# A change to a kernel

A Trainium2 kernel in raw Bass. Each change is traced through the code before it is run; then its result is given, and at the end why.

## The inputs

The reference program's inputs, by name, type and shape:

~~~text
x: float32 [4, 256, 256]
ctx_512: float32 [4, 256, 64]
g_xattn: float32 [1]
g_ffn: float32 [1]
L0_xattn_W: float32 [1, 128]
L0_xattn_b: float32 [1]
L0_ffn_w_router: float32 [256, 32]
L0_ffn_corr_bias: float32 [32]
L0_ffn_gate_w: float32 [32, 256, 176]
L0_ffn_up_w: float32 [32, 256, 176]
L0_ffn_down_w: float32 [32, 176, 256]
L0_ffn_sh_gate_w: float32 [256, 352]
L0_ffn_sh_up_w: float32 [256, 352]
L0_ffn_sh_down_w: float32 [352, 256]
~~~

## The kernel

This version passes the check below. Parts that the changes do not touch are left out, as marked.

~~~python
from contextlib import ExitStack
import concourse.bass as bass
from concourse import mybir
F32 = mybir.dt.float32
BF16 = mybir.dt.bfloat16
I32 = mybir.dt.int32
ALU = mybir.AluOpType
ACT = mybir.ActivationFunctionType
P = 128
P_ASEM = 0.6
EPS = 1e-5
TOPK = 6
GROUPS = 8
TOPK_GROUPS = 4
RING = 4
# ... lines 16 to 18 left out
def gated_xattn_moe(nc, x, ctx, g_xattn, g_ffn, w_adj, b_adj, w_router, corr_bias, gate_w, up_w, down_w,
                    sh_gate_w, sh_up_w, sh_down_w, out):
    B, N, H = x.shape
    D = ctx.shape[2]
    E, _, M = gate_w.shape
    T = B * N
    J = T // P
    HALVES = N // P
    K = H // P
    M2 = M - P
    SH = sh_gate_w.shape[1] // M
# ... lines 30 to 42 stand in the diff
            return stack.enter_context(nc.sbuf_tensor(name, shape, dt))
        def bank(name):
            return stack.enter_context(nc.psum_tensor(name, [P, 512], F32))
        def sem(name):
            return stack.enter_context(nc.semaphore(name))
        rows_dram = nc.dram_tensor("rows_dram", [IDLE + P, ROW], F32, kind="Internal").ap()
        sums_dram = [nc.dram_tensor(f"sum{i}_dram", [T + P, H], F32, kind="Internal").ap() for i in range(SUMS)]
        wgu = sb("wgu", [P, E, K, 2 * M])
        wd0 = sb("wd0", [P, E, H])
        wd1 = sb("wd1", [M2, E, H])
        sgu = sb("sgu", [P, SH, K, 2 * M])
        sd0 = sb("sd0", [P, SH, H])
        sd1 = sb("sd1", [M2, SH, H])
        xs = sb("xs", [P, J, H])
        rows = sb("rows", [P, J, ROW])
        xn = rows[:, :, 0:H]
        comb = rows[:, :, H:H + E]
        xnT = sb("xnT", [P, K, T])
        ctxT = xnT[0:D, 0, :]
        ident = sb("ident", [P, P])
        before = sb("before", [P, P], BF16)
        ones = sb("ones", [P, P], BF16)
        pad_rows = sb("pad_rows", [P, ROW])
# ... lines 66 to 68 left out
        part_f = sb("part_f", [P, 1])
        wij = sb("wij", [D, 2])
        wj_wide = sb("wj_wide", [D, P])
        badj = sb("badj", [P, 1])
        gates = sb("gates", [P, 2])
        tg = sb("tg", [P, 2])
        kx = sb("kx", [P, 2])
        cb = sb("cb", [P, E])
        wr = sb("wr", [P, K, E])
# ... lines 78 to 83 stand in the diff
        sib = sb("sib", [P, J])
        scores = sb("scores", [P, J, E])
        gkey = sb("gkey", [P, J, GROUPS + 8 - TOPK_GROUPS])
        gmark = sb("gmark", [P, J, GROUPS + 8 - TOPK_GROUPS])
        best = sb("best", [P, J, 8])
        key = sb("key", [P, J, E + 8 - TOPK])
        mark = sb("mark", [P, J, E + 8 - TOPK])
        chosen = sb("chosen", [P, J, E])
        chosen_b = sb("chosen_b", [P, J, E], BF16)
# ... lines 93 to 100 left out
        tile_of = sb("tile_of", [P, 2])
        used = sb("used", [P, 1])
        tiles = sb("tiles", [2, P], I32)
        pad_at = sb("pad_at", [1, E], I32)
        idx = sb("idx", [P, RING], I32)
        wt = sb("wt", [P, RING])
        sg = sb("sg", [P, 2, M])
        h = sb("h", [P, 2, M])
        hT = sb("hT", [P, 2, 2, P])
        y = sb("y", [P, RING, H])
# ... lines 111 to 131 stand in the diff
        s_pool = sem("s_pool")
        s_table = sem("s_table")
# ... lines 134 to 140 stand in the diff
        s_gu, s_silu, s_h, s_hT, s_hTc, s_y, s_yc = (sem(n) for n in
            ("s_gu", "s_silu", "s_h", "s_hT", "s_hTc", "s_y", "s_yc"))
        s_xT, s_xTc, s_wt, s_idx = sem("s_xT"), sem("s_xTc"), sem("s_wt"), sem("s_idx")
# ... lines 144 to 150 stand in the diff
        block = stack.enter_context(nc.Block())
        def load_experts(eng, half):
            for e in range(half * FIRST, (half + 1) * FIRST, 4):
                for w, cols in ((gate_w, slice(0, M)), (up_w, slice(M, 2 * M))):
                    eng.dma_start(wgu[:, e:e + 4, :, cols].rearrange("p e k m -> p (e k) m"),
                                  w[e:e + 4].rearrange("e (k p) m -> p (e k) m", p=P)).then_inc(s_expw[half], 16)
                eng.dma_start(wd0[:, e:e + 4, :], down_w[e:e + 4, 0:P, :].rearrange("e p c -> p e c")).then_inc(s_expw[half], 16)
                eng.dma_start(wd1[:, e:e + 4, :], down_w[e:e + 4, P:M, :].rearrange("e p c -> p e c")).then_inc(s_expw[half], 16)
        @block.sync
        def _(sp):
# ... lines 161 to 167 stand in the diff
                sp.dma_start(sgu[:, s, :, 0:M], sh_gate_w[:, cols].rearrange("(k p) m -> p k m", p=P)).then_inc(s_shw, 16)
                sp.dma_start(sgu[:, s, :, M:2 * M], sh_up_w[:, cols].rearrange("(k p) m -> p k m", p=P)).then_inc(s_shw, 16)
                sp.dma_start(sd0[:, s, :], sh_down_w[s * M:s * M + P, :]).then_inc(s_shw, 16)
                sp.dma_start(sd1[:, s, :], sh_down_w[s * M + P:(s + 1) * M, :]).then_inc(s_shw, 16)
            load_experts(sp, 0)
            load_experts(sp, 1)
# ... lines 174 to 180 stand in the diff
            sp.wait_ge(s_pads, 16 * (E + 1))
            sp.wait_ge(s_scat, 16 * J * TOPK)
            sp.wait_ge(s_tiles, 1)
# ... lines 184 to 204 stand in the diff
                             xs[:, b * HALVES:(b + 1) * HALVES, :]).then_inc(s_out, 16)
            sp.wait_ge(s_out, 16 * B)
        @block.gpsimd
        def _(pool):
            made = [0]
            def chain(ins):
                made[0] += 1
                ins.then_inc(s_pool, 1)
                pool.wait_ge(s_pool, made[0])
            chain(pool.memset(ident[:, :], 0.0))
            pool.affine_select(out=ident[:, :], in_=ident[:, :], compare_op=ALU.not_equal, fill=1.0,
                               base=0, pattern=[[-1, P]], channel_multiplier=1).then_inc(s_const, 1)
            pool.memset(power[:, :], -0.5)
            pool.memset(ones[:, :], 1.0).then_inc(s_const, 1)
            chain(pool.memset(before[:, :], 0.0))
            chain(pool.affine_select(out=before[:, :], in_=before[:, :], compare_op=ALU.is_ge, fill=1.0,
                                     base=0, pattern=[[-1, P]], channel_multiplier=1))
            pool.iota(part_i[:, :], pattern=[[0, 1]], base=0, channel_multiplier=1)
            chain(pool.iota(region_i[:, :], pattern=[[REGION, E]], base=1, channel_multiplier=0))
            pool.tensor_copy(region[:, :], region_i[:, :])
            pool.tensor_copy(part_f[:, :], part_i[:, :])
            pool.iota(rows[:, :, H + E:ROW].bitcast(I32).rearrange("p j o -> p (j o)"), pattern=[[P, J]], base=0,
                      channel_multiplier=1).then_inc(s_const, 1)
# ... lines 228 to 239 stand in the diff
                    pool.indirect_dma_start(rows_dram[:, :], bass.IndirectOffsetOnAxis(ap=row_i[:, j, k:k + 1], axis=0),
                                            rows[:, j, :], None).then_inc(s_scat, 16)
# ... lines 242 to 252 stand in the diff
                pool.wait_ge(s_yc, t + (J + 1))
                pool.sem_inc(s_go, 1)
                pool.indirect_dma_start(sums_dram[s % SUMS][:, :], bass.IndirectOffsetOnAxis(ap=idx[:, s:s + 1], axis=0),
# ... lines 256 to 264 stand in the diff
                act.dma_start(wij[:, c:c + 1], w_adj[:, c * D:(c + 1) * D].rearrange("o d -> d o")).then_inc(s_small, 16)
# ... lines 266 to 273 stand in the diff
            for c in range(2):
                act.wait_ge(s_ctxT, c + 1)
# ... lines 276 to 303 stand in the diff
                                     ACT.Copy).then_inc(s_xTc, 1)
            def scale_y(t, s, reused, i):
                act.wait_ge(s_y, t + (J + 1))
                act.wait_ge(s_wt, t + 1)
                if reused:
# ... lines 309 to 330 stand in the diff
            pe.wait_ge(s_ctx, 16)
            for j in range(J):
# ... lines 333 to 349 stand in the diff
                        pe.wait_ge(s_xnTc, j - 3)
# ... lines 351 to 367 stand in the diff
                mine = chosen_b[:, b * GROUP:(b + 1) * GROUP, :]
                place = pos_banks[b][:, 0:GROUP * E]
                nc.tensor.matmul(place, before[:, :], mine.rearrange("p j e -> p (j e)"), start=True, stop=False)
                for j in range(b * GROUP):
                    nc.tensor.matmul(place.rearrange("p (j e) -> p j e", e=E), ones[:, :],
                                     chosen_b[:, j:j + 1, :].to_broadcast([P, GROUP, E]), start=False, stop=False)
                for d in range(1, GROUP):
                    ins = nc.tensor.matmul(pos_banks[b][:, d * E:GROUP * E], ones[:, :],
# ... lines 376 to 387 stand in the diff
                ins.then_inc(s_gu, 1)
            def turn_h(n, par):
                pe.wait_ge(s_h, n + 1)
# ... lines 391 to 413 stand in the diff
                    ins = nc.tensor.transpose(pX[par][:, k * P:(k + 1) * P], xg[:, s, k * P:(k + 1) * P], ident[:, :])
                ins.then_inc(s_xT, 1)
            def routed_gate_up(t, par, e):
                pe.wait_ge(s_xTc, t + 1)
                gate_up(None, par, lambda k: xT[:, par, k, :], lambda k: wgu[:, bass.ds(e, 1), k, :])
            pe.wait_ge(s_expw[0], 16 * FIRST)
# ... lines 420 to 451 stand in the diff
            V = nc.vector
            def link(ins):
# ... lines 454 to 496 stand in the diff
                    ins = V.max(best[:, j, :], keys[:, j, 0:n])
                link(ins)
                link(V.memset(best[:, js.start:js.stop, top:8], ABSENT))
                for j in js:
# ... lines 501 to 507 stand in the diff
                link(V.tensor_tensor(sfc[:, g, :], scores[:, g, :],
                                     cb[:, :].unsqueeze(1).to_broadcast([P, GROUP, E]), ALU.add))
                four = sfc[:, g, :].rearrange("p j (g e) -> p (j g) e", e=PER)
                a, c, d, f = (pair[:, i, g.start * GROUPS:g.stop * GROUPS] for i in range(4))
                V.tensor_tensor(a, four[:, :, 0], four[:, :, 1], ALU.max)
                V.tensor_tensor(c, four[:, :, 0], four[:, :, 1], ALU.min)
                V.tensor_tensor(d, four[:, :, 2], four[:, :, 3], ALU.max)
                link(V.tensor_tensor(f, four[:, :, 2], four[:, :, 3], ALU.min))
# ... lines 516 to 519 left out
                link(V.tensor_tensor(gkey[:, g, 0:GROUPS], a.rearrange("p (j g) -> p j g", g=GROUPS),
                                     c.rearrange("p (j g) -> p j g", g=GROUPS), ALU.add))
                choose(js, gmark, gkey, GROUPS, TOPK_GROUPS)
                link(V.tensor_scalar(gmark[:, g, 0:GROUPS], gmark[:, g, 0:GROUPS], CHOSEN, BARRED, ALU.is_lt, ALU.mult))
                for j in js:
                    ins = V.tensor_tensor(key[:, j, 0:E].rearrange("p (g e) -> p g e", e=PER),
                                          sfc[:, j, :].rearrange("p (g e) -> p g e", e=PER),
                                          gmark[:, j, 0:GROUPS].unsqueeze(2).to_broadcast([P, GROUPS, PER]), ALU.add)
                link(ins)
                choose(js, mark, key, E, TOPK)
                V.tensor_scalar(chosen_b[:, g, :], mark[:, g, 0:E], CHOSEN, None, ALU.is_equal).then_inc(s_chosen, 1)
# ... lines 531 to 536 stand in the diff
                link(V.tensor_tensor(mark[:, g, 0:E], mark[:, g, 0:E], chosen[:, g, :], ALU.mult))
                for j in js:
# ... lines 539 to 548 stand in the diff
            link(V.tensor_tensor_scan(tend[:, :], ntile[:, :], zero_e[:, :], 0.0, ALU.add, ALU.add))
            link(V.tensor_tensor(tbase[:, :], tend[:, :], ntile[:, :], ALU.subtract))
            link(V.tensor_scalar(past[:, :], tend[:, :], part_f[:, 0:1], None, ALU.is_le))
            link(V.tensor_scalar(cur[:, :], tbase[:, :], part_f[:, 0:1], None, ALU.is_le))
            link(V.tensor_tensor(cur[:, :], cur[:, :], past[:, :], ALU.subtract))
            link(V.reduce_sum(used[:, :], cur[:, :], axis=mybir.AxisListType.X))
            link(V.reduce_sum(tile_of[:, 0:1], past[:, :], axis=mybir.AxisListType.X))
            link(V.tensor_scalar(tile_of[:, 0:1], tile_of[:, 0:1], float(E - 1), None, ALU.min))
            link(V.scalar_tensor_tensor(tbase[:, :], tbase[:, :], -float(P), region[:, :], op0=ALU.mult, op1=ALU.add))
            link(V.tensor_tensor(cur[:, :], cur[:, :], tbase[:, :], ALU.mult))
            link(V.reduce_sum(tile_of[:, 1:2], cur[:, :], axis=mybir.AxisListType.X))
            link(V.tensor_scalar(part_f[:, :], part_f[:, :], float(P), -float(IDLE + 1), ALU.mult, ALU.add))
# ... lines 561 to 588 stand in the diff
                V.tensor_copy(wt[:, s:s + 1], xg[:, s, bass.ds(e + H, 1)]).then_inc(s_wt, 1)
# ... lines 590 to 620 stand in the diff
def kernel(**inputs):
    import numpy as _np
    import concourse.bacc as _bacc
    from concourse import mybir as _mybir
    from concourse.bass_utils import run_bass_kernel_spmd as _run
    nc = _bacc.Bacc("TRN2", target_bir_lowering=False, num_devices=1)
    arrays, args = {}, []
    for name in _INS:
# ... lines 629 to 631 left out
    for i, (shape, dtype) in enumerate(_OUTS):
# ... lines 633 to 638 left out
~~~

## The check

Each version is built for the chip and then run in the instruction-level simulator with its race detector on. The run must end, and the outputs must be finite and agree with the reference within bounds. A version can fail by a data race, a semaphore race, a deadlock, NaN or inf, wrong values, a read of memory that it has not written, or a refusal by the build. The simulator fills memory that was never written with NaN and refuses most reads of bytes that still belong to an earlier tile. The race detector takes semaphore waits and drains, with what follows from them, as order. Queue order serves between TensorE's matmuls and transposes, except in the row-tile case below; on another engine it does not order a compute instruction's write after an earlier compute instruction's read, whatever the distance. It also counts as data races, when nothing orders them, two engines on one PSUM bank and 32-partition quadrant, reads included; two matmuls from different row tiles of one tiling mode into one bank and quadrant; and two Pool instructions in which different Q7 cores both read or both write the same 16 partitions, the cores being counted from each operand's start partition. A wait on an engine's compute instruction covers its earlier compute instructions. Most reads of SBUF or PSUM bytes last written under another tensor's name are refused, padding included.

## Change 1, to the kernel above

~~~diff
--- before.py
+++ after.py
@@ -30,13 +30,15 @@
     PER = E // GROUPS
     PAIRS = T * TOPK
     TILES = (PAIRS - E) // P + E
-    TILES += -TILES % RING
+    FULL, REST = TILES // RING, TILES % RING
     ROW = H + E + 1
     REGION = T + P
     IDLE = E * REGION
     GROUP = J // B
-    SUMS = 4
+    SUMS = 2
     FIRST = E // 2
+    ACT_PADS = J
+    TABLE_TURN = 8
     UNITS = J * SH
     with ExitStack() as stack:
         def sb(name, shape, dt=F32):
@@ -78,6 +80,7 @@
         stats = sb("stats", [P, J, 6])
         mv = sb("mv", [P, J, 2])
         rstd = sb("rstd", [P, J])
+        rstd2 = sb("rstd2", [P, J])
         power = sb("power", [P, J])
         xa = sb("xa", [P, J])
         xc = sb("xc", [P, J])
@@ -111,21 +114,24 @@
         rows_flat = rows[:, :, :].rearrange("p j c -> p (j c)")
         xg = rows_flat[:, 0:RING * ROW].rearrange("p (s c) -> p s c", s=RING)
         xT = rows_flat[:, RING * ROW:RING * ROW + 2 * H].rearrange("p (s k t) -> p s k t", s=2, k=K)
-        wide = [xnT[:, :, :].rearrange("p k t -> p (k t)")] + [
-            wgu[:, a:a + 3, :, :].rearrange("p e k m -> p (e k m)")[:, 0:J * H] for a in (0, 3)]
-        sums = [rows_flat[:, 0:J * H].rearrange("p (j c) -> p j c", c=H)] + [w.rearrange("p (j c) -> p j c", c=H) for w in wide]
+        sums = [w.rearrange("p (j c) -> p j c", c=H) for w in
+                (rows_flat[:, 0:J * H], xnT[:, :, :].rearrange("p k t -> p (k t)"))]
         ctx_sb = y[:, 0:2, :].rearrange("p a (b d) -> p (a b) d", d=D)
         sig = y[:, 0:4, :]
         sfc = y[:, 0, :].rearrange("p (j e) -> p j e", e=E)
+        scoresT = hT[0:E, :, :, :].rearrange("p a k t -> p (a k t)")[:, 0:GROUP * P]
         pair = chosen[:, :, :].rearrange("p j e -> p (j e)").rearrange("p (a b) -> p a b", a=4)
         pX = [bank(f"pX{i}") for i in range(2)]
         pG = [bank(f"pG{i}") for i in range(2)]
         pH = [bank(f"pH{i}") for i in range(2)]
         pY = [bank(f"pY{i}") for i in range(2)]
-        xn_banks = [pX[0], pX[1], pY[0], pY[1]]
-        pos_banks = [pG[0], pG[1], pG[0], pG[1]]
-        count_bank, table_bank = pH[0], pH[1]
-        s_x, s_ctx, s_small, s_wr = sem("s_x"), sem("s_ctx"), sem("s_small"), sem("s_wr")
+        sj_banks = [pG[0], pG[1], pY[0], pY[1]]
+        xn_banks = [pX[0], pX[1], pG[0], pG[1]]
+        si_bank, logit_bank, score_bank = pH[0], pH[0], pH[1]
+        pos_banks = [pX[0], pX[1], pX[0], pX[1]]
+        count_bank, table_bank = pX[0], pX[1]
+        s_xin = [sem(f"s_xin{b}") for b in range(B)]
+        s_ctx, s_small, s_cb, s_wr = sem("s_ctx"), sem("s_small"), sem("s_cb"), sem("s_wr")
         s_shw, s_expw = sem("s_shw"), [sem("s_expw0"), sem("s_expw1")]
         s_const, s_clear = sem("s_const"), sem("s_clear")
         s_dve = sem("s_dve")
@@ -134,7 +140,8 @@
         s_tanh, s_ctxT, s_ctxTc, s_wide, s_sj, s_sib = (sem(n) for n in
             ("s_tanh", "s_ctxT", "s_ctxTc", "s_wide", "s_sj", "s_sib"))
         s_var, s_rstd, s_sig, s_x1 = sem("s_var"), sem("s_rstd"), sem("s_sig"), sem("s_x1")
-        s_xn, s_xnT, s_xnTc, s_logit, s_score = (sem(n) for n in ("s_xn", "s_xnT", "s_xnTc", "s_logit", "s_score"))
+        s_xn, s_xnT, s_xnTc, s_logit, s_scoreT, s_scored, s_score = (sem(n) for n in
+            ("s_xn", "s_xnT", "s_xnTc", "s_logit", "s_scoreT", "s_scored", "s_score"))
         s_chosen, s_pos, s_count, s_slot, s_tile_of, s_tableT, s_tiles, s_pad_at = (sem(n) for n in
             ("s_chosen", "s_pos", "s_count", "s_slot", "s_tile_of", "s_tableT", "s_tiles", "s_pad_at"))
         s_pads, s_scat = sem("s_pads"), sem("s_scat")
@@ -144,7 +151,7 @@
         s_go = sem("s_go")
         s_load = [sem(f"s_load{i}") for i in range(RING)]
         s_add = [sem(f"s_add{i}") for i in range(RING)]
-        s_sums = [sem(f"s_sums{b}") for b in range(B)]
+        s_sums = [[sem(f"s_sum{i}_{b}") for b in range(B)] for i in range(SUMS)]
         s_fin, s_out = sem("s_fin"), sem("s_out")
         x_rows = x.rearrange("b (h p) c -> p (b h) c", p=P)
         out_rows = out.rearrange("b (h p) c -> p (b h) c", p=P)
@@ -161,7 +168,7 @@
             sp.dma_start(ctx_sb, ctx.rearrange("b (h p) d -> p (b h) d", p=P)).then_inc(s_ctx, 16)
             for b in range(B):
                 sp.dma_start(xs[:, b * HALVES:(b + 1) * HALVES, :],
-                             x_rows[:, b * HALVES:(b + 1) * HALVES, :]).then_inc(s_x, 16)
+                             x_rows[:, b * HALVES:(b + 1) * HALVES, :]).then_inc(s_xin[b], 16)
             sp.dma_start(wr[:, :, :], w_router.rearrange("(k p) e -> p k e", p=P)).then_inc(s_wr, 16)
             for s in range(SH):
                 cols = slice(s * M, (s + 1) * M)
@@ -174,7 +181,7 @@
             sp.wait_ge(s_const, 4)
             sp.dma_start(rows_dram[IDLE:IDLE + P, :], pad_rows[:, :]).then_inc(s_pads, 16)
             sp.wait_ge(s_pad_at, 1)
-            with sp.Fori(0, E // 4) as q:
+            with sp.Fori(0, (E - ACT_PADS) // 4) as q:
                 for i in range(4):
                     at = sp.value_load(pad_at[0:1, bass.ds(q * 4 + i, 1)], min_val=0, max_val=IDLE - P)
                     sp.dma_start(rows_dram[bass.ds(at, P), :], pad_rows[:, :]).then_inc(s_pads, 16)
@@ -184,21 +191,26 @@
             def load(t, s):
                 at = sp.value_load(tiles[1:2, bass.ds(t, 1)], min_val=0, max_val=IDLE)
                 sp.dma_start(xg[:, s, :], rows_dram[bass.ds(at, P), :]).then_inc(s_load[s], 16)
+            def reload(i, s):
+                t = i * RING + s
+                sp.wait_ge(s_xT, t - (RING - 1))
+                sp.wait_ge(s_wt, t - (RING - 1))
+                sp.wait_ge(s_idx, t - (RING - 1))
+                load(t, s)
             for s in range(RING):
                 load(s, s)
-            with sp.Fori(1, TILES // RING) as i:
+            with sp.Fori(1, FULL) as i:
                 for s in range(RING):
-                    t = i * RING + s
-                    sp.wait_ge(s_xT, t - (RING - 1))
-                    sp.wait_ge(s_wt, t - (RING - 1))
-                    sp.wait_ge(s_idx, t - (RING - 1))
-                    load(t, s)
-            for s in range(RING):
-                sp.wait_ge(s_add[s], 16 * (TILES // RING))
-            for b in range(B):
-                js = slice(b * HALVES, (b + 1) * HALVES)
-                for i, into in enumerate(sums):
-                    sp.dma_start(into[:, js, :], sums_dram[i][0:T, :].rearrange("(j p) c -> p j c", p=P)[:, js, :]).then_inc(s_sums[b], 16)
+                    reload(i, s)
+            for s in range(REST):
+                reload(FULL, s)
+            for i in ((TILES - 2) % SUMS, (TILES - 1) % SUMS):
+                for s in range(i, RING, SUMS):
+                    sp.wait_ge(s_add[s], 16 * (FULL + (s < REST)))
+                for b in range(B):
+                    js = slice(b * HALVES, (b + 1) * HALVES)
+                    sp.dma_start(sums[i][:, js, :],
+                                 sums_dram[i][0:T, :].rearrange("(j p) c -> p j c", p=P)[:, js, :]).then_inc(s_sums[i][b], 16)
             for b in range(B):
                 sp.wait_ge(s_fin, b + 1)
                 sp.dma_start(out_rows[:, b * HALVES:(b + 1) * HALVES, :],
@@ -228,12 +240,15 @@
             chain(pool.memset(pad_rows[:, :], 0.0))
             chain(pool.iota(pad_rows[:, H + E:ROW].bitcast(I32), pattern=[[0, 1]], base=T, channel_multiplier=1))
             pool.sem_inc(s_const, 1)
+            pool.wait_ge(s_var, 1)
+            pool.tensor_tensor(out=rstd[:, :], in0=rstd[:, :], in1=power[:, :], op=ALU.pow).then_inc(s_rstd, 1)
+            for b in range(B):
+                g = slice(b * GROUP, (b + 1) * GROUP)
+                pool.wait_ge(s_var, b + 2)
+                pool.tensor_tensor(out=rstd2[:, g], in0=rstd2[:, g], in1=power[:, g], op=ALU.pow).then_inc(s_rstd, 1)
             for i in range(SUMS):
                 pool.dma_start(sums_dram[i].rearrange("(j p) c -> p j c", p=P),
                                pad_rows[:, 0:H].unsqueeze(1).to_broadcast([P, J + 1, H])).then_inc(s_clear, 16)
-            for n in range(2):
-                pool.wait_ge(s_var, n + 1)
-                pool.tensor_tensor(out=rstd[:, :], in0=rstd[:, :], in1=power[:, :], op=ALU.pow).then_inc(s_rstd, 1)
             for j in range(J):
                 pool.wait_ge(s_slot, j // GROUP + 1)
                 for k in range(TOPK):
@@ -242,11 +257,9 @@
             pool.wait_ge(s_clear, 16 * SUMS)
             def turn(i, s, first=False):
                 t = i * RING + s
-                if first:
-                    pool.wait_ge(s_load[s], 16)
-                else:
-                    pool.wait_ge(s_load[s], 16 * i + 16)
-                    pool.wait_ge(s_add[s], 16 * i)
+                pool.wait_ge(s_load[s], 16 * i + 16)
+                if not first or s >= SUMS:
+                    pool.wait_ge(s_add[(s - SUMS) % RING], 16 * i + (16 if s >= SUMS else 0))
                 pool.sem_inc(s_go, 1)
                 pool.tensor_copy(idx[:, s:s + 1], xg[:, s, H + E:ROW].bitcast(I32)).then_inc(s_idx, 1)
                 pool.wait_ge(s_idx, t + 1)
@@ -256,9 +269,11 @@
                                         y[:, s, :], None, compute_op=ALU.add).then_inc(s_add[s], 16)
             for s in range(RING):
                 turn(0, s, first=True)
-            with pool.Fori(1, TILES // RING) as i:
+            with pool.Fori(1, FULL) as i:
                 for s in range(RING):
                     turn(i, s)
+            for s in range(REST):
+                turn(FULL, s)
         @block.scalar
         def _(act):
             for c in range(2):
@@ -266,8 +281,8 @@
             act.dma_start(gates[:, 0:1], g_xattn.partition_broadcast(P)).then_inc(s_small, 16)
             act.dma_start(gates[:, 1:2], g_ffn.partition_broadcast(P)).then_inc(s_small, 16)
             act.dma_start(badj[:, :], b_adj.partition_broadcast(P)).then_inc(s_small, 16)
-            act.dma_start(cb[:, :], corr_bias.partition_broadcast(P)).then_inc(s_small, 16)
-            act.wait_ge(s_small, 96)
+            act.dma_start(cb[:, :], corr_bias.partition_broadcast(P)).then_inc(s_cb, 16)
+            act.wait_ge(s_small, 80)
             nc.scalar.activation(tg[:, :], gates[:, :], ACT.Sigmoid).then_inc(s_table, 1)
             act.wait_ge(s_table, 1)
             nc.scalar.activation(tg[:, :], gates[:, :], ACT.Tanh).then_inc(s_tanh, 1)
@@ -276,28 +291,35 @@
                 nc.scalar.activation(ctxT[:, c * 512:(c + 1) * 512], pX[c][0:D, :], ACT.Copy).then_inc(s_ctxTc, 1)
             act.wait_ge(s_sib, 1)
             for j in range(J):
-                b = j // HALVES
-                if j == 0:
-                    act.wait_ge(s_sj, B + 1)
+                nc.scalar.activation(xs[:, j, :], xs[:, j, :], ACT.Identity, scale=xa[:, j:j + 1],
+                                     bias=xc[:, j:j + 1]).then_inc(s_sig, 1)
+                if j % HALVES == 0:
+                    act.wait_ge(s_sj, j // HALVES + 2)
                 if j >= 4:
                     act.wait_ge(s_x1, j - 3)
-                nc.scalar.activation(sig[:, j % 4, :], pG[b // 2][:, (b % 2) * N:(b % 2 + 1) * N], ACT.Sigmoid,
+                nc.scalar.activation(sig[:, j % 4, :], sj_banks[j // HALVES][:, 0:N], ACT.Sigmoid,
                                      bias=sib[:, j:j + 1]).then_inc(s_sig, 1)
-            for j in range(0, J):
-                act.wait_ge(s_xnT, j + 1)
-                nc.scalar.activation(xnT[:, :, j * P:(j + 1) * P],
-                                     xn_banks[j % 4][:, 0:K * P].rearrange("p (k t) -> p k t", k=K),
-                                     ACT.Copy).then_inc(s_xnTc, 1)
-                if j % GROUP == GROUP - 1:
-                    b = j // GROUP
-                    act.wait_ge(s_logit, b + 1)
-                    nc.scalar.activation(scores[:, b * GROUP:(b + 1) * GROUP, :].rearrange("p j e -> p (j e)"),
-                                         pH[b % 2][:, 0:GROUP * E], ACT.Sigmoid).then_inc(s_score, 1)
+            for b in range(B):
+                for j in range(b * GROUP, (b + 1) * GROUP):
+                    act.wait_ge(s_xnT, j + 1)
+                    nc.scalar.activation(xnT[:, :, j * P:(j + 1) * P],
+                                         xn_banks[j % 4][:, 0:K * P].rearrange("p (k t) -> p k t", k=K),
+                                         ACT.Copy).then_inc(s_xnTc, 1)
+                act.wait_ge(s_logit, b + 1)
+                nc.scalar.activation(scoresT[:, :], logit_bank[0:E, 0:GROUP * P], ACT.Sigmoid).then_inc(s_scoreT, 1)
+                act.wait_ge(s_scored, b + 1)
+                nc.scalar.activation(scores[:, b * GROUP:(b + 1) * GROUP, :].rearrange("p j e -> p (j e)"),
+                                     score_bank[:, 0:GROUP * E], ACT.Copy).then_inc(s_score, 1)
             def silu(n, par):
                 act.wait_ge(s_gu, n + 1)
                 nc.scalar.activation(sg[:, par, :], pG[par][:, 0:M], ACT.Silu).then_inc(s_silu, 1)
             for n in range(UNITS):
                 silu(n, n % 2)
+                if n >= UNITS - ACT_PADS:
+                    e = E - UNITS + n
+                    act.wait_ge(s_pad_at, 1)
+                    at = act.value_load(pad_at[0:1, e:e + 1], min_val=0, max_val=IDLE - P)
+                    act.dma_start(rows_dram[bass.ds(at, P), :], pad_rows[:, :]).then_inc(s_pads, 16)
             def copy_xT(t, par):
                 act.wait_ge(s_xT, t + 1)
                 nc.scalar.activation(xT[:, par, :, :].rearrange("p k t -> p (k t)"), pX[par][:, 0:K * P],
@@ -309,22 +331,28 @@
                     act.wait_ge(s_add[s], i * 16)
                 nc.scalar.activation(y[:, s, :], pY[s % 2][:, 0:H], ACT.Copy, scale=wt[:, s:s + 1]).then_inc(s_yc, 1)
             copy_xT(0, 0)
+            copy_xT(1, 1)
             silu(UNITS, 0)
-            copy_xT(1, 1)
-            def turn(i, s, left, reused=True):
+            def turn(i, s, left=RING, first=False):
                 t = i * RING + s
+                if left > 2:
+                    copy_xT(t + 2, s % 2)
                 if left > 1:
                     silu(t + (UNITS + 1), (s + 1) % 2)
-                if left > 2:
-                    copy_xT(t + 2, s % 2)
-                scale_y(t, s, reused, i)
+                if s:
+                    scale_y(t - 1, s - 1, not first, i)
+                elif not first:
+                    scale_y(t - 1, RING - 1, i > 1 if isinstance(i, int) else True, i - 1)
             for s in range(RING):
-                turn(0, s, TILES, reused=False)
-            with act.Fori(1, TILES // RING - 1) as i:
+                turn(0, s, first=True)
+            for s in range(RING):
+                turn(1, s)
+            with act.Fori(2, FULL) as i:
                 for s in range(RING):
-                    turn(i, s, TILES)
-            for s in range(RING):
-                turn(TILES // RING - 1, s, RING - s)
+                    turn(i, s)
+            for s in range(REST):
+                turn(FULL, s, REST - s)
+            scale_y(TILES - 1, REST - 1, True, FULL)
         @block.tensor
         def _(pe):
             pe.wait_ge(s_const, 1)
@@ -333,17 +361,16 @@
                 ins = nc.tensor.transpose(pX[j // 4][0:D, (j % 4) * P:(j % 4 + 1) * P], ctx_sb[:, j, :], ident[:, :])
                 if j % 4 == 3:
                     ins.then_inc(s_ctxT, 1)
-            pe.wait_ge(s_small, 96)
+            pe.wait_ge(s_small, 80)
             pe.wait_ge(s_wide, 1)
             pe.wait_ge(s_ctxTc, 2)
             for j in range(J):
-                ins = nc.tensor.matmul(pH[0][:, j:j + 1], ctxT[:, j * P:(j + 1) * P], wij[:, 0:1], start=True, stop=True)
+                ins = nc.tensor.matmul(si_bank[:, j:j + 1], ctxT[:, j * P:(j + 1) * P], wij[:, 0:1], start=True, stop=True)
             ins.then_inc(s_sj, 1)
             for b in range(B):
-                nc.tensor.matmul(pG[b // 2][:, (b % 2) * N:(b % 2 + 1) * N], wj_wide[:, :],
+                nc.tensor.matmul(sj_banks[b][:, 0:N], wj_wide[:, :],
                                  ctxT[:, b * N:(b + 1) * N], start=True, stop=True).then_inc(s_sj, 1)
-            pe.wait_ge(s_wr, 16)
-            for b in range(B):
+            def router(b):
                 for j in range(b * GROUP, (b + 1) * GROUP):
                     pe.wait_ge(s_xn, j + 1)
                     if j >= 4:
@@ -351,17 +378,18 @@
                     for k in range(K):
                         ins = nc.tensor.transpose(xn_banks[j % 4][:, k * P:(k + 1) * P], xn[:, j, k * P:(k + 1) * P], ident[:, :])
                     ins.then_inc(s_xnT, 1)
+                pe.wait_ge(s_xnTc, (b + 1) * GROUP)
+                for k in range(K):
+                    ins = nc.tensor.matmul(logit_bank[0:E, 0:GROUP * P], wr[:, k, :],
+                                           xnT[:, k, b * GROUP * P:(b + 1) * GROUP * P], start=(k == 0), stop=(k == K - 1))
+                ins.then_inc(s_logit, 1)
+                pe.wait_ge(s_scoreT, b + 1)
+                if b:
+                    pe.wait_ge(s_score, b)
                 for g in range(GROUP):
-                    j = b * GROUP + g
-                    pe.wait_ge(s_xnTc, j + 1)
-                    if b >= 2:
-                        pe.wait_ge(s_score, b - 1)
-                    for k in range(K):
-                        ins = nc.tensor.matmul(pH[b % 2][:, g * E:(g + 1) * E], xnT[:, k, j * P:(j + 1) * P], wr[:, k, :],
-                                               start=(k == 0), stop=(k == K - 1))
-                ins.then_inc(s_logit, 1)
-            pe.wait_ge(s_const, 3)
-            for b in range(B):
+                    ins = nc.tensor.transpose(score_bank[:, g * E:(g + 1) * E], scoresT[:, g * P:(g + 1) * P], ident[0:E, 0:E])
+                ins.then_inc(s_scored, 1)
+            def places(b):
                 pe.wait_ge(s_chosen, b + 1)
                 if b >= 2:
                     pe.wait_ge(s_slot, b - 1)
@@ -376,12 +404,6 @@
                                            mine[:, 0:GROUP - d, :].rearrange("p j e -> p (j e)"),
                                            start=False, stop=(d == GROUP - 1))
                 ins.then_inc(s_pos, 1)
-            for j in range(J):
-                ins = nc.tensor.matmul(count_bank[:, 0:E], ones[:, :], chosen_b[:, j, :], start=(j == 0), stop=(j == J - 1))
-            ins.then_inc(s_count, 1)
-            pe.wait_ge(s_tile_of, 1)
-            nc.tensor.transpose(table_bank[0:2, 0:P], tile_of[:, :], ident[:, :]).then_inc(s_tableT, 1)
-            pe.wait_ge(s_tiles, 1)
             def gate_up(n, par, left, w):
                 for k in range(K):
                     ins = nc.tensor.matmul(pG[par][:, 0:2 * M], left(k), w(k), start=(k == 0), stop=(k == K - 1))
@@ -391,23 +413,47 @@
                 nc.tensor.transpose(pH[par][:, 0:P], h[:, par, 0:P], ident[:, :])
                 nc.tensor.transpose(pH[par][0:M2, P:2 * P], h[:, par, P:M], ident[:, :]).then_inc(s_hT, 1)
             def down(n, par, bank, w0, w1, start, stop):
-                pe.wait_ge(s_hTc, n + 1)
                 nc.tensor.matmul(bank[:, 0:H], hT[:, par, 0, :], w0, start=start, stop=False)
                 ins = nc.tensor.matmul(bank[:, 0:H], hT[0:M2, par, 1, :], w1, start=False, stop=stop)
                 if stop:
                     ins.then_inc(s_y, 1)
-            pe.wait_ge(s_shw, 16 * 4 * SH)
             def shared_gate_up(n):
                 gate_up(n, n % 2, lambda k: xnT[:, k, (n // SH) * P:(n // SH + 1) * P], lambda k: sgu[:, n % SH, k, :])
-            shared_gate_up(0)
-            for n in range(UNITS):
-                turn_h(n, n % 2)
-                if n + 1 < UNITS:
-                    shared_gate_up(n + 1)
+            def shared_down(n):
                 j, part = n // SH, n % SH
                 if part == 0 and j >= 2:
                     pe.wait_ge(s_yc, j - 1)
                 down(n, n % 2, pY[j % 2], sd0[:, part, :], sd1[:, part, :], part == 0, part == SH - 1)
+            def shared_turn(n):
+                if n + 1 < UNITS:
+                    shared_gate_up(n + 1)
+                turn_h(n, n % 2)
+                if n:
+                    shared_down(n - 1)
+            pe.wait_ge(s_wr, 16)
+            for b in range(B - 1):
+                router(b)
+            pe.wait_ge(s_const, 3)
+            places(0)
+            router(B - 1)
+            pe.wait_ge(s_shw, 16 * 4 * SH)
+            shared_gate_up(0)
+            for b in range(1, B):
+                shared_turn(b - 1)
+                places(b)
+            pe.wait_ge(s_slot, B - 1)
+            for j in range(J):
+                ins = nc.tensor.matmul(count_bank[:, 0:E], ones[:, :], chosen_b[:, j, :], start=(j == 0), stop=(j == J - 1))
+            ins.then_inc(s_count, 1)
+            for n in range(B - 1, TABLE_TURN):
+                shared_turn(n)
+            pe.wait_ge(s_tile_of, 1)
+            nc.tensor.transpose(table_bank[0:2, 0:P], tile_of[:, :], ident[:, :]).then_inc(s_tableT, 1)
+            for n in range(TABLE_TURN, UNITS):
+                shared_turn(n)
+            pe.wait_ge(s_hTc, UNITS)
+            shared_down(UNITS - 1)
+            pe.wait_ge(s_tiles, 1)
             def transpose_x(s, rounds, par):
                 pe.wait_ge(s_load[s], 16 * rounds)
                 for k in range(K):
@@ -420,32 +466,38 @@
             def look_up(t):
                 return pe.value_load(tiles[0:1, bass.ds(t, 1)], min_val=0, max_val=E - 1)
             transpose_x(0, 1, 0)
-            e_now = look_up(0)
-            routed_gate_up(0, 0, e_now)
             transpose_x(1, 1, 1)
-            def turn(i, s, left, e):
-                t = i * RING + s
-                turn_h(t + UNITS, s % 2)
-                e_next = None
-                if left > 1:
-                    e_next = look_up(t + 1)
-                    routed_gate_up(t + 1, (s + 1) % 2, e_next)
-                if left > 2:
-                    transpose_x((s + 2) % RING, i + (1 if s + 2 < RING else 2), s % 2)
-                pe.wait_ge(s_yc, t + (J - 1))
-                down(t + UNITS, s % 2, pY[s % 2], wd0[:, bass.ds(e, 1), :], wd1[:, bass.ds(e, 1), :], True, True)
-                return e_next
+            e_first = look_up(0)
+            routed_gate_up(0, 0, e_first)
+            def routed_down(t, par, e):
+                down(t + UNITS, par, pY[par], wd0[:, bass.ds(e, 1), :], wd1[:, bass.ds(e, 1), :], True, True)
+            def iteration(i, first=False, tiles=RING):
+                before_e = None if first else look_up(i * RING - 1)
+                e = look_up(i * RING)
+                for s in range(tiles):
+                    left = tiles - s if tiles < RING else RING
+                    t = i * RING + s
+                    e_next = None
+                    if left > 2:
+                        transpose_x((s + 2) % RING, i + (1 if s + 2 < RING else 2), s % 2)
+                    if left > 1:
+                        e_next = look_up(t + 1)
+                        routed_gate_up(t + 1, (s + 1) % 2, e_next)
+                    turn_h(t + UNITS, s % 2)
+                    if before_e is not None:
+                        routed_down(t - 1, (s + 1) % 2, before_e)
+                    before_e, e = e, e_next
+                return before_e
             early = (FIRST - 1) // RING
-            def iteration(i, last):
-                e = look_up(i * RING)
-                for s in range(RING):
-                    e = turn(i, s, RING - s if last else TILES, e)
-            with pe.Fori(0, early) as i:
-                iteration(i, False)
+            iteration(0, first=True)
+            with pe.Fori(1, early) as i:
+                iteration(i)
             pe.wait_ge(s_expw[1], 16 * FIRST)
-            with pe.Fori(early, TILES // RING - 1) as i:
-                iteration(i, False)
-            iteration(TILES // RING - 1, True)
+            with pe.Fori(early, FULL) as i:
+                iteration(i)
+            e_last = iteration(FULL, tiles=REST)
+            pe.wait_ge(s_hTc, TILES + UNITS)
+            routed_down(TILES - 1, (REST - 1) % 2, e_last)
         @block.vector
         def _(dve):
             made = [0]
@@ -454,43 +506,52 @@
                 made[0] += 1
                 ins.then_inc(s_dve, 1)
                 dve.wait_ge(s_dve, made[0])
-            dve.wait_ge(s_small, 96)
+            dve.wait_ge(s_small, 80)
             V.tensor_copy(wj_wide[:, :], wij[:, 1:2].to_broadcast([D, P])).then_inc(s_wide, 1)
             V.memset(gkey[:, :, :], ABSENT)
             V.memset(key[:, :, :], ABSENT)
             V.memset(zero_e[:, :], 0.0)
+            for j in range(J):
+                if j % HALVES == 0:
+                    dve.wait_ge(s_xin[j // HALVES], 16)
+                ins = V.bn_stats(stats[:, j, :], xs[:, j, :])
+            link(ins)
+            for j in range(J):
+                ins = V.bn_aggr(mv[:, j, :], stats[:, j, :])
+            link(ins)
+            V.tensor_scalar(rstd[:, :], mv[:, :, 1], EPS, None, ALU.add).then_inc(s_var, 1)
             dve.wait_ge(s_tanh, 1)
             V.tensor_scalar(kx[:, 0:1], tg[:, 0:1], 1.0 - P_ASEM, None, ALU.mult)
             link(V.tensor_scalar(kx[:, 1:2], tg[:, 0:1], P_ASEM, None, ALU.mult))
-            def norm_stats(n):
-                for j in range(J):
-                    if n == 0 and j % HALVES == 0:
-                        dve.wait_ge(s_x, 16 * B)
-                    ins = V.bn_stats(stats[:, j, :], xs[:, j, :])
-                link(ins)
-                for j in range(J):
-                    ins = V.bn_aggr(mv[:, j, :], stats[:, j, :])
-                link(ins)
-                V.tensor_scalar(rstd[:, :], mv[:, :, 1], EPS, None, ALU.add).then_inc(s_var, 1)
-                dve.wait_ge(s_rstd, n + 1)
-            norm_stats(0)
+            dve.wait_ge(s_rstd, 1)
             link(V.tensor_scalar(xa[:, :], rstd[:, :], kx[:, 0:1], None, ALU.mult))
             link(V.scalar_tensor_tensor(xc[:, :], mv[:, :, 0], -1.0, xa[:, :], op0=ALU.mult, op1=ALU.mult))
             link(V.tensor_scalar(xa[:, :], xa[:, :], 1.0, None, ALU.add))
             dve.wait_ge(s_sj, 1)
-            V.tensor_scalar(sib[:, :], pH[0][:, 0:J], badj[:, 0:1], None, ALU.add).then_inc(s_sib, 1)
-            for j in range(J):
-                ins = V.tensor_scalar(xs[:, j, :], xs[:, j, :], xa[:, j:j + 1], xc[:, j:j + 1], ALU.mult, ALU.add)
-            link(ins)
-            for j in range(J):
-                dve.wait_ge(s_sig, j + 1)
-                V.scalar_tensor_tensor(xs[:, j, :], sig[:, j % 4, :], kx[:, 1:2], xs[:, j, :],
-                                       op0=ALU.mult, op1=ALU.add).then_inc(s_x1, 1)
-            dve.wait_ge(s_x1, J)
-            norm_stats(1)
-            for j in range(J):
-                V.tensor_scalar(xn[:, j, :], xs[:, j, :], mv[:, j, 0:1], rstd[:, j:j + 1],
-                                ALU.subtract, ALU.mult).then_inc(s_xn, 1)
+            V.tensor_scalar(sib[:, :], si_bank[:, 0:J], badj[:, 0:1], None, ALU.add).then_inc(s_sib, 1)
+            def norm_group(b):
+                dve.wait_ge(s_rstd, b + 2)
+                for j in range(b * GROUP, (b + 1) * GROUP):
+                    V.tensor_scalar(xn[:, j, :], xs[:, j, :], mv[:, j, 0:1], rstd2[:, j:j + 1],
+                                    ALU.subtract, ALU.mult).then_inc(s_xn, 1)
+            for b in range(B):
+                js = range(b * GROUP, (b + 1) * GROUP)
+                for j in js:
+                    dve.wait_ge(s_sig, 2 * j + 2)
+                    ins = V.scalar_tensor_tensor(xs[:, j, :], sig[:, j % 4, :], kx[:, 1:2], xs[:, j, :],
+                                                 op0=ALU.mult, op1=ALU.add).then_inc(s_x1, 1)
+                dve.wait_ge(s_x1, js.stop)
+                for j in js:
+                    ins = V.bn_stats(stats[:, j, :], xs[:, j, :])
+                link(ins)
+                for j in js:
+                    ins = V.bn_aggr(mv[:, j, :], stats[:, j, :])
+                link(ins)
+                V.tensor_scalar(rstd2[:, js.start:js.stop], mv[:, js.start:js.stop, 1], EPS, None, ALU.add).then_inc(s_var, 1)
+                if b:
+                    norm_group(b - 1)
+            norm_group(B - 1)
+            dve.wait_ge(s_cb, 16)
             dve.wait_ge(s_const, 4)
             def choose(js, marks, keys, n, top):
                 for j in js:
@@ -501,7 +562,7 @@
                     ins = V.match_replace(out=marks[:, j, :], in_to_replace=best[:, j, :], in_values=keys[:, j, :],
                                           imm_value=CHOSEN)
                 link(ins)
-            for b in range(B):
+            def choose_experts(b):
                 js = range(b * GROUP, (b + 1) * GROUP)
                 g = slice(js.start, js.stop)
                 dve.wait_ge(s_score, b + 1)
@@ -531,6 +592,9 @@
                 link(V.tensor_scalar(chosen[:, g, :], mark[:, g, 0:E], CHOSEN, None, ALU.is_equal))
                 V.scalar_tensor_tensor(comb[:, g, :], scores[:, g, :], tg[:, 1:2], chosen[:, g, :],
                                        op0=ALU.mult, op1=ALU.mult)
+            def choose_rows(b):
+                js = range(b * GROUP, (b + 1) * GROUP)
+                g = slice(js.start, js.stop)
                 dve.wait_ge(s_pos, b + 1)
                 link(V.tensor_tensor(mark[:, g, 0:E], pos_banks[b][:, 0:GROUP * E].rearrange("p (j e) -> p j e", e=E),
                                      region[:, :].unsqueeze(1).to_broadcast([P, GROUP, E]), ALU.add))
@@ -539,10 +603,37 @@
                     ins = V.max(best[:, j, :], mark[:, j, 0:E])
                 link(ins)
                 V.tensor_scalar(row_i[:, g, :], best[:, g, :], -1.0, None, ALU.add).then_inc(s_slot, 1)
+            def gate(n, par):
+                dve.wait_ge(s_silu, n + 1)
+                V.tensor_tensor(h[:, par, :], sg[:, par, :], pG[par][:, M:2 * M], ALU.mult).then_inc(s_h, 1)
+            def copy_hT(n, par):
+                dve.wait_ge(s_hT, n + 1)
+                V.tensor_copy(hT[:, par, 0, :], pH[par][:, 0:P])
+                V.tensor_copy(hT[0:M2, par, 1, :], pH[par][0:M2, P:2 * P]).then_inc(s_hTc, 1)
+            def shared_out(j):
+                dve.wait_ge(s_y, j + 1)
+                V.scalar_tensor_tensor(xs[:, j, :], pY[j % 2][:, 0:H], tg[:, 1:2], xs[:, j, :],
+                                       op0=ALU.mult, op1=ALU.add).then_inc(s_yc, 1)
+            def shared_turn(n):
+                copy_hT(n, n % 2)
+                if n + 1 < UNITS:
+                    gate(n + 1, (n + 1) % 2)
+                if n >= SH + 1 and (n - 1) % SH == 0:
+                    shared_out((n - 1) // SH - 1)
+            choose_experts(0)
+            choose_rows(0)
+            gate(0, 0)
+            for b in range(1, B):
+                choose_experts(b)
+                shared_turn(b - 1)
+                choose_rows(b)
+            dve.wait_ge(s_const, 4)
             dve.wait_ge(s_count, 1)
             link(V.tensor_copy(ntile[:, :], count_bank[:, 0:E]))
             V.scalar_tensor_tensor(pad_at[0:1, :], ntile[0:1, :], -1.0, region[0:1, :],
                                    op0=ALU.add, op1=ALU.add).then_inc(s_pad_at, 1)
+            for n in range(B - 1, TABLE_TURN - 1):
+                shared_turn(n)
             link(V.tensor_scalar(cnt_i[:, 0, :], ntile[:, :], float(P - 1), None, ALU.add))
             link(V.tensor_scalar(cnt_i[:, 1, :], cnt_i[:, 0, :], P.bit_length() - 1, None, ALU.logical_shift_right))
             link(V.tensor_scalar(ntile[:, :], cnt_i[:, 1, :], 1.0, None, ALU.max))
@@ -561,28 +652,14 @@
             link(V.scalar_tensor_tensor(tile_of[:, 1:2], used[:, :], part_f[:, 0:1], tile_of[:, 1:2],
                                         op0=ALU.mult, op1=ALU.add))
             V.tensor_scalar(tile_of[:, 1:2], tile_of[:, 1:2], float(IDLE), None, ALU.add).then_inc(s_tile_of, 1)
+            for n in range(TABLE_TURN - 1, TABLE_TURN + 1):
+                shared_turn(n)
             dve.wait_ge(s_tableT, 1)
             V.tensor_copy(tiles[:, :], table_bank[0:2, 0:P]).then_inc(s_tiles, 1)
             dve.wait_ge(s_tiles, 1)
-            def gate(n, par):
-                dve.wait_ge(s_silu, n + 1)
-                V.tensor_tensor(h[:, par, :], sg[:, par, :], pG[par][:, M:2 * M], ALU.mult).then_inc(s_h, 1)
-            def copy_hT(n, par):
-                dve.wait_ge(s_hT, n + 1)
-                V.tensor_copy(hT[:, par, 0, :], pH[par][:, 0:P])
-                V.tensor_copy(hT[0:M2, par, 1, :], pH[par][0:M2, P:2 * P]).then_inc(s_hTc, 1)
-            gate(0, 0)
-            for n in range(UNITS):
-                if n + 1 < UNITS:
-                    gate(n + 1, (n + 1) % 2)
-                if n >= 2:
-                    dve.wait_ge(s_y, n // SH - 1 if n % SH == 0 else (n - 1) // SH)
-                copy_hT(n, n % 2)
-                if n % SH == SH - 1:
-                    j = n // SH
-                    dve.wait_ge(s_y, j + 1)
-                    V.scalar_tensor_tensor(xs[:, j, :], pY[j % 2][:, 0:H], tg[:, 1:2], xs[:, j, :],
-                                           op0=ALU.mult, op1=ALU.add).then_inc(s_yc, 1)
+            for n in range(TABLE_TURN + 1, UNITS):
+                shared_turn(n)
+            shared_out(J - 1)
             def copy_weight(t, s, rounds):
                 e = dve.value_load(tiles[0:1, bass.ds(t, 1)], min_val=0, max_val=E - 1)
                 dve.wait_ge(s_load[s], 16 * rounds)
@@ -590,31 +667,29 @@
             copy_weight(0, 0, 1)
             gate(UNITS, 0)
             copy_weight(1, 1, 1)
-            def turn(i, s, left, first=False):
+            def turn(i, s, left=RING):
                 t = i * RING + s
-                if not first or s >= 2:
-                    dve.wait_ge(s_y, t + (J - 1))
                 copy_hT(t + UNITS, s % 2)
                 if left > 1:
                     gate(t + (UNITS + 1), (s + 1) % 2)
                 if left > 2:
-                    if not first or s >= 2:
-                        dve.wait_ge(s_yc, t + (J - 1))
                     copy_weight(t + 2, (s + 2) % RING, i + (1 if s + 2 < RING else 2))
             for s in range(RING):
-                turn(0, s, TILES, first=True)
-            with dve.Fori(1, TILES // RING - 1) as i:
+                turn(0, s)
+            with dve.Fori(1, FULL) as i:
                 for s in range(RING):
-                    turn(i, s, TILES)
-            for s in range(RING):
-                turn(TILES // RING - 1, s, RING - s)
-            for b in range(B):
-                js = slice(b * HALVES, (b + 1) * HALVES)
-                dve.wait_ge(s_sums[b], 16 * RING)
-                V.tensor_tensor(sums[0][:, js, :], sums[0][:, js, :], sums[1][:, js, :], ALU.add)
-                link(V.tensor_tensor(sums[2][:, js, :], sums[2][:, js, :], sums[3][:, js, :], ALU.add))
-                link(V.tensor_tensor(xs[:, js, :], xs[:, js, :], sums[0][:, js, :], ALU.add))
-                V.tensor_tensor(xs[:, js, :], xs[:, js, :], sums[2][:, js, :], ALU.add).then_inc(s_fin, 1)
+                    turn(i, s)
+            for s in range(REST):
+                turn(FULL, s, REST - s)
+            for n, i in enumerate(((TILES - 2) % SUMS, (TILES - 1) % SUMS)):
+                for b in range(B):
+                    js = slice(b * HALVES, (b + 1) * HALVES)
+                    dve.wait_ge(s_sums[i][b], 16)
+                    ins = V.tensor_tensor(xs[:, js, :], xs[:, js, :], sums[i][:, js, :], ALU.add)
+                    if n:
+                        ins.then_inc(s_fin, 1)
+                if n == 0:
+                    link(ins)
 _INS = ['x', 'ctx_512', 'g_xattn', 'g_ffn', 'L0_xattn_W', 'L0_xattn_b', 'L0_ffn_w_router', 'L0_ffn_corr_bias',
         'L0_ffn_gate_w', 'L0_ffn_up_w', 'L0_ffn_down_w', 'L0_ffn_sh_gate_w', 'L0_ffn_sh_up_w', 'L0_ffn_sh_down_w']
 _OUTS = [((4, 256, 256), 'float32')]
~~~

### Trace

1. The diff, in order.
- Constants: FULL, REST replace the rounding of TILES; SUMS 4→2; ACT_PADS, TABLE_TURN are new.
- `rstd2` is new; `sums` becomes two views (rows, xnT); `scoresT` is a view of hT.
- Banks: `sj_banks`, `xn_banks`, `logit_bank`, `score_bank`, `pos_banks`, count and table banks move.
- Semaphores: s_xin per batch, s_cb, s_scoreT, s_scored, s_sums per sum and batch.
- SP: fewer pads, `reload`, REST tail, ordered sum loads.
- Pool: three pow steps, an s_add wait on tile t-2, REST tail.
- ACT: Identity on xs, transposed sigmoid, eight pads, scale_y one tile late.
- PE: router/places/shared units interleaved; down one unit late; several waits removed.
- DVE: grouped norm, interleaved selection, several s_y and s_yc waits removed, new final sum.

2. Sizes. Output (4,256,256) gives B=4, H=256, T=1024, J=8, K=2, GROUP=2. `pair` with PER=4 gives E=32; the old s_y formulas fit SH=2, so UNITS=16. TILES = 6112//128+32 = 79, FULL=19, REST=3. Can 79 tiles be too few? Empty experts count as one tile; exceeding 79 would need 32 empty experts, which is impossible. ROW=289; rows has 2312 words, enough for sums[0] at 2048.

3. Small loads. s_small now counts wij 2, gates 2, badj 1 = 80, and every waiter uses 80. cb has `dve.wait_ge(s_cb, 16)` before selection. Closed.

4. First norm. DVE waits s_xin per batch, increments s_var, and Pool raises rstd. `power` was written before later `chain` waits. Group b writes rstd2 and brings s_var to b+2; Pool waits b+2; norm_group(b) waits s_rstd b+2. The second bn_aggr overwrites mv only after the linked xc read. All ordered.

5. ACT's in-place xs. `act.wait_ge(s_sib, 1)` covers the linked xa, xc and the first bn_stats. Each j raises s_sig twice, and DVE waits 2j+2, so both are done. sig slot j%4 waits s_x1 j-3: for j=4, value 1, which DVE gives after s_sig 2. No cycle.

6. Is pG still being read by the sigmoid when router writes it as xn bank? j=2 goes to pG[0], after s_xn 3. norm_group(1) follows DVE's s_sig 8, so sigmoids 0..3, all reads of pG[0] and pG[1], are over. pX: PE waited s_ctxTc 2. xnT overwrites ctxT only after s_xnT, which covers the sj matmuls.

7. Router scores. The logit matmul writes pH[0][0:32, 0:256] from wr [128,32] and xnT [128,256]. si_bank was read before s_sib, which precedes s_xn. ACT writes scoresT after s_logit; PE waits s_scoreT b+1, and the transpose [32,128] with ident[0:32,0:32] gives [128,32] in pH[1]. score_bank reuse waits s_score b; scoresT reuse follows ACT's s_scored wait. Legal shapes, and all row tiles are tile 0.

8. places. places(0) uses pX[0], whose last xn copy (j=4) router(2) waited for; router(3) uses j=6,7, that is pG. places(2) and (3) wait s_slot 1 and 2. Count goes to pX[0] after s_slot 3, which covers choose_rows(2). Table goes to pX[1] after s_tile_of, past choose_rows(3). Does `pair` destroy `chosen`, which it aliases? choose_rows(b-1) finishes reading group b-1 before choose_experts(b). Closed by the call order.

9. Shared units. hT wait in down is gone: does PE read hT too early? shared_turn(n) runs turn_h(n), waiting s_h n+1; DVE issues copy_hT(n-1) before gate(n), so that wait covers it, then down(n-1) follows. pH[n%2] was read by copy_hT(n-2), also covered. copy_hT(n) waits s_hT n+1, after down(n-2) in PE order, so hT is free; the Trainium skill states that matmuls complete in program order. turn_h(1) overwrites score_bank: s_h 2 needs s_silu 2, and ACT's silus follow all four score copies. turn_h(0) is covered likewise, and copy_hT(0) over scoresT follows router(3) on PE.

10. Cycles around the table. PE units 0,1,2 match DVE's loop. After count, PE runs 3..7; DVE runs 3..6, then the tile arithmetic. PE's turn_h(7) needs gate(7), issued in DVE turn 6. DVE then does 7 and 8; copy_hT(8) needs PE turn 8, after s_tile_of, already given. shared_down(4) needs s_yc 1; DVE's shared_out(0) is in turn 3 and needs s_y 1 from PE turn 2. shared_out(2) in turn 7 needs down(5) of PE turn 6. No cycle.

11. Pads. SP does 6·4=24; ACT does e = 32-16+n for n=8..15, so 24..31. With the idle pad this is 33·16, the value awaited. ACT reads pad_rows after s_pad_at, which follows DVE's inserted s_const 4 wait. pad_at does not depend on silu 8. The wait is for the full total, so mixed issuers are harmless.

12. Routed pipeline, ACT and PE at tile t. PE: transpose t+2, gate_up t+1, turn_h t, down t-1. pX[t%2] was copied before gate_up(t), by s_xTc t+1. copy_xT(t+2) waits for a transpose after gate_up(t) read xT. The removed s_yc wait before down(t-1) on pY: is tile t-3 still being read? turn_h(t) waits gate(t), which waits silu(t), issued by ACT in turn t-1 after scale_y(t-3) of turn t-2. Covered. For t-1=0 the reader is shared_out, before gate(17) on DVE. The s_yc increments of DVE (8) therefore precede ACT's first.

13. wt slot. copy_weight(t+2) replaces tile t-2's weight. The preceding gate(t+1) waited a silu that ACT issues after scale_y(t-2). Closed. y slot: scale_y of tile 4i+s waits s_add[s] 16·i; at s=0 the call passes i-1, and for i=1 tile 3 is not reused. Right.

14. Progress. load(t) needs the idx of t-4; Pool reaches it after s_yc of t-5, scaled in ACT turn t-4, which needs PE turn t-4 and load t-2. No cycle.

15. Tail. i=19: PE transposes 78 with rounds 20; gate_ups 77, 78; downs 75, 76, 77, then 78 after s_hTc 95. ACT: copy 78, silus, scale_y 75..77, then 78. e_last is tile 78's expert. Early loop ends at i=2, gating up to tile 12, whose expert is at most 12 < 16.

16. Accumulation. Both sums take alternating tiles. Turn s≥2 waits s_add[s-2] at 16i+16; s<2 waits s_add[s+2] at 16i: tile t-2 exactly. The skill's DMA page says an accumulate must wait for the earlier one's semaphore; this does. idx slot reuse follows since t-2 was issued after t-4 finished.

17. Final. SP loads sum 1 into xnT after s_add[1]=320 and s_add[3]=304; sum 0 into rows after 320 and 320, past the tile 78 readers of xg and xT. DVE adds sum 1, links, then adds sum 0 with s_fin. Both contributions are included, once each.

18. Weighing. No fault was met. The riskiest access is routed_down's write of pY without its old s_yc wait; it is closed by `silu(t + (UNITS + 1), ...)` standing after the previous turn's scale_y, with gate and turn_h waiting on it. The remaining doubt is in left-out lines. The forecast is a pass.

Verdict before the run: it passes the check (chance of passing: 83 in 100).

### Result

The version failed with a data race.

~~~text
PsumBankConflict: PSUM bank conflict (core 0): PE WRITE(pY0) and the earlier Activation READ(pY0) both use PSUM bank 6, partitions 0-31, and nothing orders them: the earlier instruction is Activation instruction #301 and engine PE is only synchronized with Activation instructions through #300.
Prior Instruction I-1129 : ACT Activation wait:S[s_add0]>=304 out=[dt.float32@y_set:[[1024, 128], [1, 256]]] in=[dt.float32@pY0_set:[[512, 128], [1, 256]], 0, dt.float32@wt_set:[[4, 128], [1, 1]], 0] func=ActivationFunctionType.Copy  update:S[s_yc]++1
Current Instruction I-2164 :  PE Matmult out=[dt.float32@pY0_set:[[512, 128], [1, 256]]] in=[dt.float32@wd0_set:R[PE_tmp_2162][[8192, 128], [1, 256]], dt.float32@hT_set:[[512, 128], [1, 128]]] start_tensor_calc=True stop_tensor_calc=False tile_size=(128, 128) tile_position=(0, 0) 
~~~

## Trying a fix

The message names PE's matmul into pY0 and the earlier ACT read of pY0, whose wait s_add0>=304 is 16·19. That read is scale_y of tile 76; the writer is the closing `routed_down(TILES - 1, ...)`, tile 78. Inside the iterations, down(t-1) follows turn_h(t), and hence silu(t), which ACT issues after scale_y(t-3). The closing down has no silu(79) behind it. It waits only for s_hTc 95, which leads back to silu(78), and ACT issues that just before scale_y(76): #300 is covered, #301 is not. The change set this off by dropping `pe.wait_ge(s_yc, t + (J - 1))`. The closing down needs s_yc 8+77=85, TILES + J - 2. The in-loop downs keep their cover, and shared_down(15) continues unit 14's bank, which waited, so one wait suffices.

~~~diff
--- before.py
+++ after.py
@@ -498,4 +498,5 @@
             e_last = iteration(FULL, tiles=REST)
             pe.wait_ge(s_hTc, TILES + UNITS)
+            pe.wait_ge(s_yc, TILES + J - 2)
             routed_down(TILES - 1, (REST - 1) % 2, e_last)
         @block.vector
~~~

The eight shared increments and tiles 0 to 76 make 85, so the wait ends only after scale_y(76) has read pY0. No cycle arises: that read needs down(76), already issued by PE, and the add of tile 72. The later s_yc increments come from ACT after the counted ones. The final sums and output were traced as ordered, but a race hidden behind this late fault remains possible. Chance of passing: 92 in 100.

The patched version passed the check.

The run confirms that the one `s_yc` wait removes the reported conflict, and that 85 is a count the run reaches without deadlock; it shows nothing about a chip, where the patched version was not run. The patch cures the fault. It gives up only the freedom of tile 78's down matmuls to start before `scale_y` of tile 76 has read the bank.

## Why change 1 failed

The rule that decides is in the message and on the Trainium skill's PSUM page: a TensorE write and a ScalarE read of one bank and quadrant must be ordered, whatever data they touch. Before the change, PE's own `s_yc` wait stood in front of each routed down and gave that order directly, for the last tile as for the others. On a chip an overlap would raise PSUM_COLLISION or corrupt tile 76 (not run).

The trace in hindsight. Step 12 proved the steady case, "turn_h(t) waits gate(t), which waits silu(t), issued by ACT in turn t-1 after scale_y(t-3) of turn t-2", and that is right while a turn_h(t) stands before down(t-1). Step 15 then listed "then 78 after s_hTc 95" for the tail without asking which ACT read that wait covers. Step 18 called the pY access closed on the steady chain, which is false for the closing down of tile 78.

Substituting t-1 = 78 would have shown it: the chain needs turn_h(79), which does not exist.

Step 1 miscounts: Pool makes 1 + B = 5 pow steps, not three; nothing later rests on that.

To carry over. When a software-pipelined loop drops an explicit bank wait because a later stage implies it, redo the chain for the peeled last trip, where that stage is absent, and check which earlier reader the remaining wait covers.
